# A change to a kernel

A Trainium2 kernel in raw Bass. Each change is traced through the code before it is run; then its result is given, and at the end why.

## The inputs

From the reference program:

~~~python
kernel_name = 'mk_prb_d1_jaxref_r4_488456'
_drawn_inputs = setup_inputs
def setup_inputs(seed: int=0):
    np.random.seed(seed)
    _w = jnp.asarray
    def _L0_attn_setup():
        import jax, jax.numpy as jnp
        import numpy as np
        B, L, D = (4, 1024, 256)
        LN_EPS = 1e-05
        SCAN_EPS = 1e-08
        key = jax.random.key(seed)
        ks = jax.random.split(key, 5)
        s = 1.0 / np.sqrt(D)
        return {'X': jax.random.normal(ks[0], (B, L, D), dtype=jnp.float32), 'Wa': jax.random.normal(ks[1], (D, D), dtype=jnp.float32) * s, 'ba': jnp.zeros((D,), dtype=jnp.float32), 'Wb': jax.random.normal(ks[2], (D, D), dtype=jnp.float32) * s, 'bb': jnp.zeros((D,), dtype=jnp.float32), 'Wc': jax.random.normal(ks[3], (D, D), dtype=jnp.float32) * s, 'bc': jnp.zeros((D,), dtype=jnp.float32), 'gamma': jnp.ones((D,), dtype=jnp.float32), 'beta': jnp.zeros((D,), dtype=jnp.float32), 'h0': jax.random.normal(ks[4], (1, D), dtype=jnp.float32)}
    _L0_attn_in = _L0_attn_setup()
    def _L0_ffn_setup():
        import jax, jax.numpy as jnp
        import numpy as np
        EMB = 256
        FF = 4 * EMB
        def _ternary(w):
            scale = jnp.maximum(jnp.mean(jnp.abs(w)), 1e-08)
            w_t = jnp.clip(jnp.round(w / scale), -1.0, 1.0)
            return w + jax.lax.stop_gradient(w_t - w)
        key = jax.random.key(seed)
        kx, k1, k2, kb1, kb2 = jax.random.split(key, 5)
        x = jax.random.normal(kx, (4, 512, EMB), dtype=jnp.float32)
        lim1 = 1.0 / np.sqrt(EMB)
        lim2 = 1.0 / np.sqrt(FF)
        W1 = jax.random.uniform(k1, (FF, EMB), jnp.float32, -lim1, lim1)
        b1 = jax.random.uniform(kb1, (FF,), jnp.float32, -lim1, lim1)
        W2 = jax.random.uniform(k2, (EMB, FF), jnp.float32, -lim2, lim2)
        b2 = jax.random.uniform(kb2, (EMB,), jnp.float32, -lim2, lim2)
        return {'x': x, 'W1': W1, 'b1': b1, 'W2': W2, 'b2': b2}
    _L0_ffn_in = _L0_ffn_setup()
    _d = {'L0_attn_X': _L0_attn_in['X'], 'L0_attn_Wa': _L0_attn_in['Wa'], 'L0_attn_ba': _L0_attn_in['ba'], 'L0_attn_Wb': _L0_attn_in['Wb'], 'L0_attn_bb': _L0_attn_in['bb'], 'L0_attn_Wc': _L0_attn_in['Wc'], 'L0_attn_bc': _L0_attn_in['bc'], 'L0_attn_gamma': _L0_attn_in['gamma'], 'L0_attn_beta': _L0_attn_in['beta'], 'L0_attn_h0': _L0_attn_in['h0'], 'L0_ffn_W1': _L0_ffn_in['W1'], 'L0_ffn_b1': _L0_ffn_in['b1'], 'L0_ffn_W2': _L0_ffn_in['W2'], 'L0_ffn_b2': _L0_ffn_in['b2']}
    _x0 = _d['L0_attn_X']
    _d['L0_attn_X'] = jax.random.normal(jax.random.fold_in(jax.random.key(seed), 1), (4, 1024, 256), dtype=_x0.dtype)
    del _x0
    return _d
def setup_inputs(seed=0):
    import zlib
    import numpy as np
    out = dict(_drawn_inputs(seed))
    spreads = {'L0_attn_ba': (0.0, 0.8),
     'L0_attn_bb': (0.0, 2.0),
     'L0_attn_bc': (0.0, 2.0),
     'L0_attn_gamma': (1.0, 0.6),
     'L0_attn_beta': (0.0, 0.8)}
    factors = {'L0_attn_Wa': 8.0,
     'L0_attn_Wb': 8.0,
     'L0_attn_Wc': 8.0,
     'L0_attn_h0': 39.373,
     'L0_ffn_b1': 24.272,
     'L0_ffn_b2': 64.0}
    for name, (base, spread) in spreads.items():
        noise = np.random.default_rng([zlib.crc32(name.encode()), seed]).standard_normal(out[name].shape)
        drawn = base * np.exp(spread * noise) if base else spread * noise
        out[name] = jnp.asarray(drawn.astype(out[name].dtype))
    for name, factor in factors.items():
        out[name] = (out[name] * factor).astype(out[name].dtype)
    return out
~~~

## The kernel

This version passes the check below. Parts that the changes do not touch are left out, as marked.

~~~python
from contextlib import ExitStack
import concourse.bass as bass
from concourse import mybir
P = 128
ALU = mybir.AluOpType
ACT = mybir.ActivationFunctionType
AXIS = mybir.AxisListType
F32 = mybir.dt.float32
F16 = mybir.dt.float16
LN_EPS = 1e-5
SCAN_EPS = 1e-8
TERNARY_EPS = 1e-8
ROW_SCALE = 2.0**10
WEIGHT_SCALE = 2.0**6
PROJ_SCALE = ROW_SCALE * WEIGHT_SCALE
LOG_FLOOR = 2.0**-63
ROUNDER = 1.5 * 2.0**23
G_BUFFERS = 4
PIECES = 4
def build(nc, X, Wa, ba, Wb, bb, Wc, bc, gamma, beta, h0, W1, b1, W2, b2, out):
    TILES, L, D = X.shape
    FF = W1.shape[0]
    SUBS = L // P
    KB = D // P
    FB = FF // P
    HALF = L // 2
    HSUBS = SUBS // 2
    NPROJ = 3 * KB
    BN = 6
    PAIRS = SUBS // 2
    assert L == 1024 and KB == 2 and FB == 8 and D == 2 * P and FF == L and TILES >= 3
    PROJ_BIAS, STATE0, B2, B1 = 0, NPROJ, NPROJ + KB, NPROJ + 2 * KB
    NPAR = B1 + FB
    x_rows = X.rearrange("b (s p) d -> p b s d", p=P)
    out_rows = out.rearrange("b (s p) d -> p b s d", p=P)
    with ExitStack() as ctx:
        def sb(name, shape, dt=F32):
            return ctx.enter_context(nc.sbuf_tensor(name, shape, dt))
        def sem(name):
            return ctx.enter_context(nc.semaphore(name))
        slot = [ctx.enter_context(nc.psum_tensor(f"slot{i}", [P, L], F32)) for i in range(4)]
# ... lines 42 to 48 left out
        x_hi = sb("x_hi", [P, SUBS, KB, P], F16)
# ... lines 50 to 52 left out
        gate = [sb(f"gate{i}", [P, KB, L]) for i in range(2)]
        keep = sb("keep", [P, KB, L])
        state = sb("state", [P, KB, L])
# ... lines 56 to 70 left out
        averager = sb("averager", [P, P])
        log_floor = sb("log_floor", [P, 1])
        gamma_rows = sb("gamma_rows", [KB, P])
        beta_rows = sb("beta_rows", [P, D])
        beta_terms = sb("beta_terms", [P, NPROJ, D], F16)
        beta_sums = sb("beta_sums", [P, NPROJ])
        par_rows = sb("par_rows", [NPAR, P])
        par = sb("par", [P, NPAR])
        bias_proj = sb("bias_proj", [P, NPROJ])
        bias_scaled = sb("bias_scaled", [P, NPROJ])
        gamma_scaled = sb("gamma_scaled", [P, KB])
        state0_scaled = sb("state0_scaled", [P, KB])
        abs_sums = sb("abs_sums", [P, 2])
        scales = sb("scales", [P, 2])
        per_scale = sb("per_scale", [P, 2])
# ... lines 86 to 89 left out
        w2T = sb("w2T", [P, FB, D], F16)
        def flat(t, a, b):
            return t[:, a:b, :].rearrange("p a b -> p (a b)")
        w_proj = flat(gelu, 0, 2)[:, 0:NPROJ * D].rearrange("p (j d) -> p j d", d=D)
        w1_rows = flat(g_hi, 0, 4).bitcast(F32)
        w1_tern = flat(g_lo, 0, 2)
        magnitudes = flat(g_lo, 4, 6)
        w2_rows = flat(gate[1], 0, 2)
        w2_tern = flat(g_lo, 6, 8)
        piece_loaded = [sem(f"piece_loaded{i}") for i in range(PIECES)]
        x_loaded = [sem(f"x_loaded{i}") for i in range(TILES)]
        gamma_loaded = sem("gamma_loaded")
        beta_loaded = sem("beta_loaded")
        par_loaded = sem("par_loaded")
        proj_loaded = [sem(f"proj_loaded{i}") for i in range(3)]
        w1_loaded = sem("w1_loaded")
        w2_loaded = sem("w2_loaded")
        out_stored = sem("out_stored")
        pool_consts = sem("pool_consts")
# ... lines 109 to 112 left out
        par_turned = sem("par_turned")
        par_ready = sem("par_ready")
        proj_turned = sem("proj_turned")
        proj_hi = sem("proj_hi")
        proj_lo = sem("proj_lo")
        beta_summed = sem("beta_summed")
        bias_summed = sem("bias_summed")
        bias_ready = sem("bias_ready")
        abs_summed = sem("abs_summed")
        mean_abs = sem("mean_abs")
        mean_floored = sem("mean_floored")
# ... lines 124 to 142 left out
        x_turned = sem("x_turned")
        x_hi_first = sem("x_hi_first")
        x_lo_first = sem("x_lo_first")
# ... lines 146 to 155 left out
        decay_done = sem("decay_done")
        log_done = sem("log_done")
        keep_done = sem("keep_done")
        in_summed = sem("in_summed")
        read_summed = sem("read_summed")
        term_done = sem("term_done")
        state_done = sem("state_done")
# ... lines 163 to 171 left out
        def tile_rows(t, first, n):
            at = (t * SUBS + first) * D
            return rows[:, at:at + n * D]
        def gate_slot(t, e):
            return slot[e] if t == 0 else slot[2 + e]
        in_slot, read_slot = slot[2], slot[3]
        x_turn_slot = (slot[3], slot[1])
        def pair_sums(i):
            return slot[i // 2][:, i % 2 * HALF:(i % 2 + 1) * HALF]
        @block.sync
        def _(sp):
# ... lines 183 to 208 left out
            def turn_x_hi(t):
                turn_x_part(t, x_hi_rows, x_hi, x_hi_made, x_hi_turned)
            def turn_x_lo(t):
                turn_x_part(t, x_lo_rows, x_lo, x_lo_made, x_lo_turned)
# ... lines 213 to 231 left out
            for t in range(TILES):
                for i in range(PAIRS):
                    store(t, i)
                if t + 2 < TILES:
                    turn_z(t + 2)
                    turn_x_hi(t + 2)
                    turn_x_lo(t + 2)
            sp.wait_ge(out_stored, 16 * PAIRS * TILES)
        @block.gpsimd
        def _(pool):
            nc.gpsimd.memset(ident[:], 0.0).then_inc(ident_started, 1)
            pool.wait_ge(ident_started, 1)
            nc.gpsimd.affine_select(out=ident[:], in_=ident[:], compare_op=ALU.not_equal, fill=1.0,
                                    base=0, pattern=[[-1, P]], channel_multiplier=1).then_inc(ident_made, 1)
            nc.gpsimd.memset(minus_half[:], -0.5).then_inc(pool_consts, 1)
            nc.gpsimd.memset(averager[:], 1.0 / (FF * D)).then_inc(pool_consts, 1)
            nc.gpsimd.memset(log_floor[:], LOG_FLOOR).then_inc(pool_consts, 1)
            def norm_rsqrts(t, c, done):
                pool.wait_ge(moments_done, done)
                nc.gpsimd.tensor_tensor(rsqrts[:, t, :, c], with_eps[:, t, :, c], minus_half[:, :, c],
                                        ALU.pow).then_inc(rsqrts_done, 1)
            def second_norm(t):
# ... lines 254 to 260 left out
                for s in range(SUBS):
                    nc.gpsimd.tensor_scalar(zn[:, s, :], tile_rows(t, s, 1), minus_mean[:, t, s:s + 1],
                                            rsqrts[:, t, 1, s:s + 1], ALU.add, ALU.mult).then_inc(zn_done, 1)
            def residuals(t):
                pool.wait_ge(shifts_done, 4 * t + 4)
# ... lines 266 to 314 left out
        def _(act):
            act.dma_start(gamma_rows[:], gamma.rearrange("(k p) -> k p", p=P)).then_inc(gamma_loaded, 16)
            act.dma_start(w_proj[:, 0:KB, :], Wa.rearrange("(k p) d -> p k d", p=P)).then_inc(proj_loaded[0], 16)
            act.dma_start(beta_rows[:], beta.rearrange("(a d) -> a d", a=1).broadcast_to([P, D])
                          ).then_inc(beta_loaded, 16)
            for at, v in ((PROJ_BIAS, ba), (PROJ_BIAS + KB, bb), (PROJ_BIAS + 2 * KB, bc),
                          (STATE0, h0.rearrange("a d -> (a d)")), (B2, b2), (B1, b1)):
                n = v.shape[0] // P
                act.dma_start(par_rows[at:at + n, :], v.rearrange("(k p) -> k p", p=P)).then_inc(par_loaded, 16)
            act.wait_ge(pool_consts, 3)
            nc.scalar.activation(table_probe[:], log_floor[:], ACT.Sigmoid)
            def high_weights(src, j0, j1, n):
                act.wait_ge(proj_turned, n)
                width = (j1 - j0) * P
                for k in range(KB):
                    nc.scalar.activation(w_hi[:, k, j0 * P:j1 * P], src[:, k * width:(k + 1) * width], ACT.Copy,
                                         scale=gamma_scaled[:, k:k + 1]).then_inc(proj_hi, 1)
            def high_first(h, turned, src, dst, done):
                act.wait_ge(turned, h + 1)
                nc.scalar.activation(dst[:, h * HSUBS:(h + 1) * HSUBS].rearrange("p s k q -> p (s k q)"), src[:], ACT.Copy,
                                     scale=ROW_SCALE).then_inc(done, 1)
            def magnitude_sums(m, w, loaded):
                act.wait_ge(loaded, 16)
                if m:
                    act.wait_ge(abs_summed, m)
                nc.scalar.activation(magnitudes, w, ACT.Abs, accum_out=abs_sums[:, m:m + 1]).then_inc(abs_summed, 1)
            act.wait_ge(gamma_ready, 1)
            high_weights(slot[0], 0, KB, 1)
            high_first(0, z_turned, slot[2], z_hi[0], z_hi_first)
# ... lines 344 to 347 left out
            def gates(t):
                for e in range(KB):
                    act.wait_ge(gate_summed, KB * t + e + 1)
                    if t == 1:
                        act.wait_ge(w2_ternary, 2)
                    if t >= 2:
                        act.wait_ge(state_done, KB * (t - 2) + e + 1)
                    nc.scalar.activation(gate[t % 2][:, e, :], gate_slot(t, e)[:], ACT.Sigmoid, bias=bias_proj[:, e:e + 1],
                                         scale=1.0 / PROJ_SCALE).then_inc(gate_done, 1)
            def logs(t):
                for e in range(KB):
                    act.wait_ge(decay_done, KB * t + e + 1)
                    nc.scalar.activation(keep[:, e, :], keep[:, e, :], ACT.Ln, bias=log_floor[:, 0:1],
                                         scale=1.0 / SCAN_EPS).then_inc(log_done, 1)
            def keeps(t):
                for e in range(KB):
                    act.wait_ge(log_done, KB * t + e + 1)
                    nc.scalar.activation(keep[:, e, :], keep[:, e, :], ACT.Sigmoid).then_inc(keep_done, 1)
            def high_z(t):
                act.wait_ge(zn_done, SUBS * t + SUBS)
                if t >= 2:
                    act.wait_ge(z_hi_turned, 16 * (t - 1))
                nc.scalar.activation(z_hi_rows[:], zn[:].rearrange("p s d -> p (s d)"), ACT.Copy,
                                     scale=ROW_SCALE).then_inc(z_hi_made, 1)
            def high_x(t):
                act.wait_ge(xn_done, SUBS * t + SUBS)
                if t >= 2:
                    act.wait_ge(x_hi_turned, 16 * (t - 1))
                    act.wait_ge(x_lo_made, t - 1)
                nc.scalar.activation(x_hi_rows[:], xn[:].rearrange("p s d -> p (s d)"), ACT.Copy,
                                     scale=ROW_SCALE).then_inc(x_hi_made, 1)
            def g_high(t, f):
                act.wait_ge(gelu_done, FB * t + f + 1)
                if t >= 1 and f == 0:
                    act.wait_ge(down_summed, PAIRS * t)
                nc.scalar.copy(g_hi[:, f, :], gelu[:, f % G_BUFFERS, :]).then_inc(g_hi_done, 1)
            def mixed(t, e):
                act.wait_ge(read_done, KB * t + e + 1)
                nc.scalar.activation(state[:, e, :], state[:, e, :], ACT.Identity, bias=par[:, B2 + e:B2 + e + 1],
                                     scale=1.0 / (PROJ_SCALE * PROJ_SCALE)).then_inc(mixed_done, 1)
            act.wait_ge(bias_summed, 1)
            gates(0)
            high_first(0, x_turned, x_turn_slot[0], x_hi, x_hi_first)
            logs(0)
            high_first(1, x_turned, x_turn_slot[1], x_hi, x_hi_first)
            keeps(0)
            act.wait_ge(beta_summed, NPROJ)
            for t in range(TILES):
                for f in range(FB):
                    act.wait_ge(up_summed, FB * t + f + 1)
                    n = FB * t + f - G_BUFFERS + 1
                    if n > 0:
                        act.wait_ge(g_lo_done, n)
                    nc.scalar.activation(gelu[:, f % G_BUFFERS, :], slot[f % 2][:], ACT.Gelu,
                                         bias=par[:, B1 + f:B1 + f + 1], scale=1.0 / ROW_SCALE).then_inc(gelu_done, 1)
                    if f >= 1:
                        g_high(t, f - 1)
                    if t == 0 and f == 2:
                        high_z(1)
                    if t + 1 < TILES and f == (5 if t == 0 else 2):
                        high_x(t + 1)
                    if f == 4:
                        mixed(t, 0)
                g_high(t, FB - 1)
                mixed(t, 1)
                if t + 1 < TILES:
                    gates(t + 1)
                    logs(t + 1)
                    keeps(t + 1)
                if t + 2 < TILES:
                    high_z(t + 2)
        @block.tensor
        def _(pe):
            def half_subs(half):
                return slice(half * HSUBS, (half + 1) * HSUBS)
            def turn_weights(dst, i0, i1):
                n = (i1 - i0) * KB
                for i in range(i0, i1):
                    pe.wait_ge(proj_loaded[i], 16)
                for k in range(KB):
                    for j in range(n):
                        mm = nc.tensor.transpose(dst[:, (k * n + j) * P:(k * n + j + 1) * P],
                                                 w_proj[:, i0 * KB + j, k * P:(k + 1) * P], ident[:])
                mm.then_inc(proj_turned, 1)
            def turn_half(h, src, dst, turned):
                for s in range(HSUBS):
                    for k in range(KB):
                        mm = nc.tensor.transpose(dst[:, (s * KB + k) * P:(s * KB + k + 1) * P],
                                                 src[:, h * HSUBS + s, k * P:(k + 1) * P], ident[:])
                mm.then_inc(turned, 1)
            def average_magnitude(m, dst):
                pe.wait_ge(abs_summed, m + 1)
                nc.tensor.matmul(dst, averager[:], abs_sums[:, m:m + 1], start=True, stop=True).then_inc(mean_abs, 1)
            def project(t, dst, j):
                hi, lo = z_hi[t % 2], z_lo[t % 2]
                passes = [(w, z, k) for w, z in ((w_hi, hi), (w_lo, hi), (w_hi, lo)) for k in range(KB)]
                for n, (w, z, k) in enumerate(passes):
                    for half in range(2):
                        c = slice(half * HALF, (half + 1) * HALF)
                        mm = nc.tensor.matmul(dst[:, c], w[:, k, j * P:(j + 1) * P], z[:, half_subs(half), k, :],
                                              start=(n == 0), stop=(n == len(passes) - 1))
                return mm
            def project_gates_half(h):
                for e in range(KB):
                    c = slice(h * HALF, (h + 1) * HALF)
                    for n, (w, z) in enumerate(((w_hi, z_hi[0]), (w_lo, z_hi[0]), (w_hi, z_lo[0]))):
                        if n == 2:
                            pe.wait_ge(z_lo_first, h + 1)
                        for k in range(KB):
                            mm = nc.tensor.matmul(slot[e][:, c], w[:, k, e * P:(e + 1) * P], z[:, half_subs(h), k, :],
                                                  start=(n == 0 and k == 0), stop=(n == 2 and k == KB - 1))
                    if h == 1:
                        mm.then_inc(gate_summed, 1)
            def keep_warm(n):
                still = averager[:].bitcast(F16)
                for _ in range(n):
                    nc.tensor.matmul(slot[3][:, 0:D], still[:, 0:P], still, start=True, stop=True)
            pe.wait_ge(ident_made, 1)
            pe.wait_ge(gamma_loaded, 16)
            nc.tensor.transpose(slot[0][:, HALF:HALF + KB], gamma_rows[:], ident[0:KB, 0:KB]).then_inc(gamma_turned, 1)
            pe.wait_ge(pool_consts, 2)
            keep_warm(16)
            turn_weights(slot[0], 0, 1)
            keep_warm(8)
            pe.wait_ge(par_loaded, 16 * 6)
            nc.tensor.transpose(slot[1][:, 0:NPAR], par_rows[:], ident[0:NPAR, 0:NPAR]).then_inc(par_turned, 1)
            pe.wait_ge(rsqrts_done, 1)
            keep_warm(12)
            for h in range(2):
                pe.wait_ge(zn_done, HSUBS * (h + 1))
                turn_half(h, zn, slot[2 + h], z_turned)
            pe.wait_ge(proj_lo, KB)
            pe.wait_ge(par_ready, 1)
            pe.wait_ge(z_hi_first, 1)
            project_gates_half(0)
            turn_weights(slot[2], 1, 3)
            pe.wait_ge(z_hi_first, 2)
            pe.wait_ge(z_lo_first, 2)
            average_magnitude(0, slot[3][:, 0:1])
            project_gates_half(1)
            pe.wait_ge(xn_done, HSUBS)
            pe.wait_ge(mean_floored, 1)
            turn_half(0, xn, x_turn_slot[0], x_turned)
            pe.wait_ge(proj_lo, 2 * KB)
            project(0, in_slot, KB).then_inc(in_summed, 1)
            pe.wait_ge(gate_done, 1)
            average_magnitude(1, slot[0][:, HALF:HALF + 1])
            pe.wait_ge(x_lo_first, 1)
            project(0, read_slot, 2 * KB).then_inc(read_summed, 1)
            pe.wait_ge(gate_done, 2)
            pe.wait_ge(xn_done, SUBS)
            turn_half(1, xn, x_turn_slot[1], x_turned)
            def up(t, f):
                if f < 2:
                    if t == 0:
                        pe.wait_ge(w1_turned, 32)
                        pe.wait_ge(x_lo_first, 2)
                        if f == 0:
                            pe.wait_ge(decay_done, KB)
                            pe.wait_ge(mean_floored, 2)
                    else:
                        pe.wait_ge(x_hi_turned, 16 * t)
                        pe.wait_ge(x_lo_turned, 16 * t)
                        pe.wait_ge(out_done, PAIRS * (t - 1) + 2 * (f + 1))
                else:
                    pe.wait_ge(gelu_done, FB * t + f - 1)
                dst = slot[f % 2]
                for k in range(KB):
                    for n, xs in enumerate((x_hi, x_lo)):
                        for half in range(2):
                            c = slice(half * HALF, (half + 1) * HALF)
                            mm = nc.tensor.matmul(dst[:, c], w1T[:, f, k, :], xs[:, half_subs(half), k, :],
                                                  start=(k == 0 and n == 0), stop=(k == KB - 1 and n == 1))
                mm.then_inc(up_summed, 1)
            def turn_mixed(s):
                for e in range(KB):
# ... lines 524 to 527 left out
            def down(s, f, g):
                return nc.tensor.matmul(pair_sums(s // 2)[:, s % 2 * D:(s % 2 + 1) * D], g[:, f, s * P:(s + 1) * P],
                                        w2T[:, f, :], start=(g is g_hi and f == 0 and s % 2 == 0), stop=False,
                                        skip_group_check=True)
            def project_in(t, e):
                if e == 0:
                    pe.wait_ge(decay_done, KB * t + KB)
                else:
                    pe.wait_ge(state_done, KB * t + 1)
                project(t, in_slot, KB + e).then_inc(in_summed, 1)
            def project_read(t, e):
                if e == 0:
                    pe.wait_ge(gate_done, KB * t + 2)
                else:
                    pe.wait_ge(read_done, KB * t + 1)
                project(t, read_slot, 2 * KB + e).then_inc(read_summed, 1)
            def project_gates(t):
                pe.wait_ge(z_hi_turned, 16 * t)
                pe.wait_ge(z_lo_turned, 16 * t)
                for e in range(KB):
                    pe.wait_ge((state_done, read_done)[e], KB * t)
                    project(t, gate_slot(t, e), e).then_inc(gate_summed, 1)
            for t in range(TILES):
                for f in range(FB):
# ... lines 552 to 556 left out
                    elif f == (3 if t == 0 else 5):
                        project_in(t, 1)
                        project_read(t, 1)
                if t < TILES - 1:
                    project_gates(t + 1)
                if t == 0:
                    pe.wait_ge(w2_turned, 16 * KB)
# ... lines 564 to 566 left out
                        pe.wait_ge(g_hi_done, FB * t + f + 1)
                        for s in range(h * HSUBS, (h + 1) * HSUBS):
                            down(s, f, g_hi)
                pe.wait_ge(g_lo_done, FB * t + FB)
                for s in range(SUBS):
                    for f in range(FB):
                        down(s, f, g_lo)
# ... lines 574 to 576 left out
                    if s % 2 == 1:
                        mm.then_inc(down_summed, 1)
        @block.vector
        def _(dve):
            ALL = slice(0, SUBS)
            def statistics(t, s0=0, s1=SUBS):
                for s in range(s0, s1):
                    if t == 0:
                        if s % (SUBS // PIECES) == 0:
                            dve.wait_ge(piece_loaded[s // (SUBS // PIECES)], 16)
                    elif s == 0:
                        dve.wait_ge(x_loaded[t], 16)
                    nc.vector.bn_stats(bn[:, s, :], tile_rows(t, s, 1)).then_inc(bn_done, 1)
            def moments(t, g, done, c=ALL):
                dve.wait_ge(bn_done, done)
                nc.vector.tensor_tensor(mean_gap[:, c], bn[:, c, 1], bn[:, c, 4], ALU.subtract).then_inc(halves_done, 1)
                nc.vector.tensor_tensor(mean_sum[:, c], bn[:, c, 1], bn[:, c, 4], ALU.add).then_inc(halves_done, 1)
                nc.vector.tensor_tensor(square_sum[:, c], bn[:, c, 2], bn[:, c, 5], ALU.add).then_inc(halves_done, 1)
                dve.wait_ge(halves_done, 4 * g + 1)
                nc.vector.scalar_tensor_tensor(gap_square[:, c], mean_gap[:, c], 0.25, mean_gap[:, c],
                                               ALU.mult, ALU.mult).then_inc(halves_done, 1)
                dve.wait_ge(halves_done, 4 * g + 2)
                nc.vector.tensor_scalar(minus_mean[:, t, c], mean_sum[:, c], -0.5, None,
                                        ALU.mult).then_inc(moments_done, 1)
                dve.wait_ge(halves_done, 4 * g + 4)
                nc.vector.scalar_tensor_tensor(var[:, t, c], square_sum[:, c], 1.0 / D, gap_square[:, c],
                                               ALU.mult, ALU.add).then_inc(moments_done, 1)
                dve.wait_ge(moments_done, 4 * g + 2)
                nc.vector.tensor_scalar(with_eps[:, t, 0, c], var[:, t, c], LN_EPS, None,
                                        ALU.add).then_inc(moments_done, 1)
                dve.wait_ge(moments_done, 4 * g + 3)
                nc.vector.scalar_tensor_tensor(with_eps[:, t, 1, c], with_eps[:, t, 0, c], LN_EPS, var[:, t, c],
                                               ALU.mult, ALU.add).then_inc(moments_done, 1)
            def norm(dst, which, t, s, done):
                nc.vector.tensor_scalar(dst[:, s, :], tile_rows(t, s, 1), minus_mean[:, t, s:s + 1],
                                        rsqrts[:, t, which, s:s + 1], ALU.add, ALU.mult).then_inc(done, 1)
            def shifts(t):
                dve.wait_ge(rsqrts_done, t + 2)
                nc.vector.tensor_scalar(growth[:, t, :], rsqrts[:, t, 0, :], 1.0, None, ALU.add).then_inc(shifts_done, 1)
                nc.vector.tensor_tensor(shift[:, t, :], minus_mean[:, t, :], rsqrts[:, t, 0, :],
                                        ALU.mult).then_inc(shifts_done, 1)
                dve.wait_ge(shifts_done, 4 * t + 1)
                nc.vector.reciprocal(per_growth[:, t, :], growth[:, t, :]).then_inc(shifts_done, 1)
                dve.wait_ge(shifts_done, 4 * t + 3)
                nc.vector.tensor_tensor(shift[:, t, :], shift[:, t, :], per_growth[:, t, :],
                                        ALU.mult).then_inc(shifts_done, 1)
            def first_norm(t):
                dve.wait_ge(rsqrts_done, t + 2)
                if t == 1:
                    dve.wait_ge(x_turned, 2)
                else:
                    dve.wait_ge(x_hi_made, t - 1)
                    dve.wait_ge(x_lo_made, t - 1)
                for s in range(SUBS):
                    norm(xn, 0, t, s, xn_done)
            def low_weights(src, j0, j1, n):
                width = (j1 - j0) * P
                for k in range(KB):
                    dve.wait_ge(proj_hi, n + (KB if width < HALF else k + 1))
                    nc.vector.scalar_tensor_tensor(w_lo[:, k, j0 * P:j1 * P], src[:, k * width:(k + 1) * width],
                                                   gamma_scaled[:, k:k + 1], w_hi[:, k, j0 * P:j1 * P],
                                                   ALU.mult, ALU.subtract).then_inc(proj_lo, 1)
            def low_first(h, hi, lo, src, hi_done, done):
                dve.wait_ge(hi_done, h + 1)
                c = slice(h * HSUBS, (h + 1) * HSUBS)
                nc.vector.scalar_tensor_tensor(lo[:, c].rearrange("p s k q -> p (s k q)"), src[:], ROW_SCALE,
                                               hi[:, c].rearrange("p s k q -> p (s k q)"),
                                               ALU.mult, ALU.subtract).then_inc(done, 1)
            def low_rows(lo, hi, of, made, made_count, turned, turned_count, done):
                dve.wait_ge(made, made_count)
                if turned_count > 0:
                    dve.wait_ge(turned, turned_count)
                nc.vector.scalar_tensor_tensor(lo[:], of[:].rearrange("p s d -> p (s d)"), ROW_SCALE, hi[:],
                                               ALU.mult, ALU.subtract).then_inc(done, 1)
            def low_z(t):
                low_rows(z_lo_rows, z_hi_rows, zn, z_hi_made, t, z_lo_turned, 16 * (t - 1), z_lo_made)
            def low_x(t):
                dve.wait_ge(xn_done, SUBS * t + SUBS)
                low_rows(x_lo_rows, x_hi_rows, xn, x_hi_made, t, x_lo_turned, 16 * (t - 1), x_lo_made)
            def beta_dots(j0, j1):
                for j in range(j0, j1):
                    if j % KB == 0:
                        dve.wait_ge(proj_loaded[j // KB], 16)
                    nc.vector.scalar_tensor_tensor(beta_terms[:, j, :], w_proj[:, j, :], 1.0, beta_rows[:],
                                                   ALU.mult, ALU.mult,
                                                   accum_out=beta_sums[:, j:j + 1]).then_inc(beta_summed, 1)
            def biases(n, j0, j1):
                dve.wait_ge(beta_summed, j1)
                dve.wait_ge(par_ready, 1)
                nc.vector.tensor_tensor(bias_proj[:, j0:j1], beta_sums[:, j0:j1], par[:, PROJ_BIAS + j0:PROJ_BIAS + j1],
                                        ALU.add).then_inc(bias_summed, 1)
                if n == 1:
                    dve.wait_ge(bias_summed, 2)
                    nc.vector.tensor_scalar(bias_scaled[:, j0:j1], bias_proj[:, j0:j1], PROJ_SCALE, None,
                                            ALU.mult).then_inc(bias_ready, 1)
            def scale(m, mean):
                dve.wait_ge(mean_abs, m + 1)
                nc.vector.tensor_scalar(scales[:, m:m + 1], mean, TERNARY_EPS, None, ALU.max).then_inc(mean_floored, 1)
                dve.wait_ge(mean_floored, m + 1)
                nc.vector.reciprocal(per_scale[:, m:m + 1], scales[:, m:m + 1]).then_inc(scale_ready, 1)
            def place_zero(t):
                dve.wait_ge(gate_done, KB * t + 1)
                nc.vector.memset(gate_slot(t, 0)[:, 0:1], 0.0).then_inc(zero_placed, 1)
                dve.wait_ge(zero_placed, t + 1)
            def decay(t, e):
                dve.wait_ge(gate_done, KB * t + e + 1)
                if t >= 1:
                    dve.wait_ge(term_done, KB * (t - 1) + e + 1)
                nc.vector.tensor_tensor_scan(keep[:, e, :], gate[t % 2][:, e, :],
                                             gate_slot(t, 0)[:, 0:1].broadcast_to([P, L]), 1.0,
                                             ALU.mult, ALU.add).then_inc(decay_done, 1)
            def term(t, e):
                n = KB * t + e + 1
                dve.wait_ge(in_summed, n)
                dve.wait_ge(keep_done, n)
                nc.vector.scalar_tensor_tensor(in_slot[:], in_slot[:], bias_scaled[:, KB + e:KB + e + 1],
                                               keep[:, e, :], ALU.add, ALU.mult).then_inc(term_done, 1)
            def advance(t, e):
                n = KB * t + e + 1
                dve.wait_ge(term_done, n)
                if t >= 1:
                    dve.wait_ge(down_summed, PAIRS * t)
                nc.vector.tensor_tensor_scan(state[:, e, :], gate[t % 2][:, e, :], in_slot[:],
                                             state0_scaled[:, e:e + 1], ALU.mult, ALU.add).then_inc(state_done, 1)
            def read(t, e):
                n = KB * t + e + 1
                dve.wait_ge(state_done, n)
                dve.wait_ge(read_summed, n)
                nc.vector.scalar_tensor_tensor(state[:, e, :], read_slot[:],
                                               bias_scaled[:, 2 * KB + e:2 * KB + e + 1], state[:, e, :],
                                               ALU.add, ALU.mult).then_inc(read_done, 1)
            def finish(t, i):
                dve.wait_ge(down_summed, PAIRS * t + i + 1)
                dve.wait_ge(residual_done, SUBS * t + 2 * i + 2)
                r = tile_rows(t, 2 * i, 2)
                nc.vector.tensor_tensor(r, pair_sums(i), r, ALU.add).then_inc(out_done, 1)
            dve.wait_ge(gamma_turned, 1)
            nc.vector.tensor_scalar(gamma_scaled[:], slot[0][:, HALF:HALF + KB], WEIGHT_SCALE, None,
                                    ALU.mult).then_inc(gamma_ready, 1)
            for h in range(2):
                statistics(0, h * HSUBS, (h + 1) * HSUBS)
# ... lines 718 to 721 left out
                    norm(zn, 1, 0, s, zn_done)
                if h == 0:
                    low_weights(slot[0], 0, KB, 0)
            dve.wait_ge(par_turned, 1)
            nc.vector.tensor_copy(par[:], slot[1][:, 0:NPAR]).then_inc(par_ready, 1)
            low_first(0, z_hi[0], z_lo[0], slot[2], z_hi_first, z_lo_first)
            dve.wait_ge(beta_loaded, 16)
            beta_dots(0, KB)
            low_first(1, z_hi[0], z_lo[0], slot[3], z_hi_first, z_lo_first)
            biases(0, 0, KB)
            scale(0, slot[3][:, 0:1])
            low_weights(slot[2], KB, NPROJ, KB)
            place_zero(0)
            decay(0, 0)
            low_first(0, x_hi, x_lo, x_turn_slot[0], x_hi_first, x_lo_first)
            scale(1, slot[0][:, HALF:HALF + 1])
            decay(0, 1)
            low_first(1, x_hi, x_lo, x_turn_slot[1], x_hi_first, x_lo_first)
            statistics(1)
            moments(1, 2, 2 * SUBS)
            beta_dots(KB, NPROJ)
            biases(1, KB, NPROJ)
            nc.vector.tensor_scalar(state0_scaled[:], par[:, STATE0:STATE0 + KB], PROJ_SCALE, None,
                                    ALU.mult).then_inc(bias_ready, 1)
            shifts(0)
            dve.wait_ge(bias_ready, 2)
            for t in range(TILES):
                if t >= 1:
# ... lines 750 to 753 left out
                    read(0, 0)
                if t + 1 < TILES:
                    first_norm(t + 1)
                    shifts(t + 1)
                    low_z(t + 1)
                if t >= 1:
                    term(t, 0)
                    advance(t, 0)
                    read(t, 0)
                    if t + 1 < TILES:
                        low_x(t + 1)
                term(t, 1)
                advance(t, 1)
                read(t, 1)
                if t == 0:
                    low_x(1)
                if t + 2 < TILES:
                    statistics(t + 2)
                    moments(t + 2, t + 3, SUBS * (t + 3))
                if t + 1 < TILES:
# ... lines 774 to 779 left out
_INS = ["L0_attn_X", "L0_attn_Wa", "L0_attn_ba", "L0_attn_Wb", "L0_attn_bb", "L0_attn_Wc", "L0_attn_bc",
        "L0_attn_gamma", "L0_attn_beta", "L0_attn_h0", "L0_ffn_W1", "L0_ffn_b1", "L0_ffn_W2", "L0_ffn_b2"]
def kernel(**inputs):
# ... lines 783 to 788 left out
    for name in _INS:
        a = _np.ascontiguousarray(inputs[name])
        arrays[f"in_{name}_dram"] = a
        args.append(nc.dram_tensor(f"in_{name}_dram", a.shape, _mybir.dt.from_np(a.dtype), kind="ExternalInput").ap())
    shape = inputs["L0_attn_X"].shape
    args.append(nc.dram_tensor("out_dram", shape, _mybir.dt.float32, kind="ExternalOutput").ap())
# ... lines 795 to 798 left out
~~~

## The check

Each version is built for the chip and then run in the instruction-level simulator with its race detector on. The run must end, and the outputs must be finite and agree with the reference within bounds. A version can fail by a data race, a semaphore race, a deadlock, NaN or inf, wrong values, a read of memory that it has not written, or a refusal by the build. The simulator fills memory that was never written with NaN and refuses most reads of bytes that still belong to an earlier tile. The race detector takes semaphore waits and drains, with what follows from them, as order. Queue order serves between TensorE's matmuls and transposes, except in the row-tile case below; on another engine it does not order a compute instruction's write after an earlier compute instruction's read, whatever the distance. It also counts as data races, when nothing orders them, two engines on one PSUM bank and 32-partition quadrant, reads included; two matmuls from different row tiles of one tiling mode into one bank and quadrant; and two Pool instructions in which different Q7 cores both read or both write the same 16 partitions, the cores being counted from each operand's start partition. A wait on an engine's compute instruction covers its earlier compute instructions. Most reads of SBUF or PSUM bytes last written under another tensor's name are refused, padding included.

## Change 1, to the kernel above

~~~diff
--- before.py
+++ after.py
@@ -29,7 +29,7 @@
     BN = 6
     PAIRS = SUBS // 2
     assert L == 1024 and KB == 2 and FB == 8 and D == 2 * P and FF == L and TILES >= 3
-    PROJ_BIAS, STATE0, B2, B1 = 0, NPROJ, NPROJ + KB, NPROJ + 2 * KB
+    PROJ_BIAS, STATE0, B2, BETA, B1 = 0, NPROJ, NPROJ + KB, NPROJ + 2 * KB, NPROJ + 3 * KB
     NPAR = B1 + FB
     x_rows = X.rearrange("b (s p) d -> p b s d", p=P)
     out_rows = out.rearrange("b (s p) d -> p b s d", p=P)
@@ -71,15 +71,13 @@
         averager = sb("averager", [P, P])
         log_floor = sb("log_floor", [P, 1])
         gamma_rows = sb("gamma_rows", [KB, P])
-        beta_rows = sb("beta_rows", [P, D])
-        beta_terms = sb("beta_terms", [P, NPROJ, D], F16)
-        beta_sums = sb("beta_sums", [P, NPROJ])
         par_rows = sb("par_rows", [NPAR, P])
         par = sb("par", [P, NPAR])
-        bias_proj = sb("bias_proj", [P, NPROJ])
+        par_scaled = sb("par_scaled", [P, NPROJ + KB])
+        bias_gate = sb("bias_gate", [P, KB])
         bias_scaled = sb("bias_scaled", [P, NPROJ])
         gamma_scaled = sb("gamma_scaled", [P, KB])
-        state0_scaled = sb("state0_scaled", [P, KB])
+        ones = sb("ones", [P, 1])
         abs_sums = sb("abs_sums", [P, 2])
         scales = sb("scales", [P, 2])
         per_scale = sb("per_scale", [P, 2])
@@ -96,10 +94,10 @@
         magnitudes = flat(g_lo, 4, 6)
         w2_rows = flat(gate[1], 0, 2)
         w2_tern = flat(g_lo, 6, 8)
+        w_beta = flat(state, 0, 2)[:, 0:NPROJ * D].rearrange("p (k n) -> p k n", k=KB)
         piece_loaded = [sem(f"piece_loaded{i}") for i in range(PIECES)]
         x_loaded = [sem(f"x_loaded{i}") for i in range(TILES)]
         gamma_loaded = sem("gamma_loaded")
-        beta_loaded = sem("beta_loaded")
         par_loaded = sem("par_loaded")
         proj_loaded = [sem(f"proj_loaded{i}") for i in range(3)]
         w1_loaded = sem("w1_loaded")
@@ -115,8 +113,9 @@
         proj_turned = sem("proj_turned")
         proj_hi = sem("proj_hi")
         proj_lo = sem("proj_lo")
+        par_scaled_made = sem("par_scaled_made")
+        beta_weighted = sem("beta_weighted")
         beta_summed = sem("beta_summed")
-        bias_summed = sem("bias_summed")
         bias_ready = sem("bias_ready")
         abs_summed = sem("abs_summed")
         mean_abs = sem("mean_abs")
@@ -246,6 +245,7 @@
             nc.gpsimd.memset(minus_half[:], -0.5).then_inc(pool_consts, 1)
             nc.gpsimd.memset(averager[:], 1.0 / (FF * D)).then_inc(pool_consts, 1)
             nc.gpsimd.memset(log_floor[:], LOG_FLOOR).then_inc(pool_consts, 1)
+            nc.gpsimd.memset(ones[:], 1.0).then_inc(pool_consts, 1)
             def norm_rsqrts(t, c, done):
                 pool.wait_ge(moments_done, done)
                 nc.gpsimd.tensor_tensor(rsqrts[:, t, :, c], with_eps[:, t, :, c], minus_half[:, :, c],
@@ -315,10 +315,8 @@
         def _(act):
             act.dma_start(gamma_rows[:], gamma.rearrange("(k p) -> k p", p=P)).then_inc(gamma_loaded, 16)
             act.dma_start(w_proj[:, 0:KB, :], Wa.rearrange("(k p) d -> p k d", p=P)).then_inc(proj_loaded[0], 16)
-            act.dma_start(beta_rows[:], beta.rearrange("(a d) -> a d", a=1).broadcast_to([P, D])
-                          ).then_inc(beta_loaded, 16)
             for at, v in ((PROJ_BIAS, ba), (PROJ_BIAS + KB, bb), (PROJ_BIAS + 2 * KB, bc),
-                          (STATE0, h0.rearrange("a d -> (a d)")), (B2, b2), (B1, b1)):
+                          (STATE0, h0.rearrange("a d -> (a d)")), (B2, b2), (BETA, beta), (B1, b1)):
                 n = v.shape[0] // P
                 act.dma_start(par_rows[at:at + n, :], v.rearrange("(k p) -> k p", p=P)).then_inc(par_loaded, 16)
             act.wait_ge(pool_consts, 3)
@@ -352,13 +350,12 @@
                         act.wait_ge(w2_ternary, 2)
                     if t >= 2:
                         act.wait_ge(state_done, KB * (t - 2) + e + 1)
-                    nc.scalar.activation(gate[t % 2][:, e, :], gate_slot(t, e)[:], ACT.Sigmoid, bias=bias_proj[:, e:e + 1],
+                    nc.scalar.activation(gate[t % 2][:, e, :], gate_slot(t, e)[:], ACT.Sigmoid, bias=bias_gate[:, e:e + 1],
                                          scale=1.0 / PROJ_SCALE).then_inc(gate_done, 1)
-            def logs(t):
-                for e in range(KB):
-                    act.wait_ge(decay_done, KB * t + e + 1)
-                    nc.scalar.activation(keep[:, e, :], keep[:, e, :], ACT.Ln, bias=log_floor[:, 0:1],
-                                         scale=1.0 / SCAN_EPS).then_inc(log_done, 1)
+            def log(t, e):
+                act.wait_ge(decay_done, KB * t + e + 1)
+                nc.scalar.activation(keep[:, e, :], keep[:, e, :], ACT.Ln, bias=log_floor[:, 0:1],
+                                     scale=1.0 / SCAN_EPS).then_inc(log_done, 1)
             def keeps(t):
                 for e in range(KB):
                     act.wait_ge(log_done, KB * t + e + 1)
@@ -385,13 +382,12 @@
                 act.wait_ge(read_done, KB * t + e + 1)
                 nc.scalar.activation(state[:, e, :], state[:, e, :], ACT.Identity, bias=par[:, B2 + e:B2 + e + 1],
                                      scale=1.0 / (PROJ_SCALE * PROJ_SCALE)).then_inc(mixed_done, 1)
-            act.wait_ge(bias_summed, 1)
+            act.wait_ge(bias_ready, 1)
             gates(0)
-            high_first(0, x_turned, x_turn_slot[0], x_hi, x_hi_first)
-            logs(0)
-            high_first(1, x_turned, x_turn_slot[1], x_hi, x_hi_first)
+            for h in range(2):
+                high_first(h, x_turned, x_turn_slot[h], x_hi, x_hi_first)
+                log(0, h)
             keeps(0)
-            act.wait_ge(beta_summed, NPROJ)
             for t in range(TILES):
                 for f in range(FB):
                     act.wait_ge(up_summed, FB * t + f + 1)
@@ -402,17 +398,21 @@
                                          bias=par[:, B1 + f:B1 + f + 1], scale=1.0 / ROW_SCALE).then_inc(gelu_done, 1)
                     if f >= 1:
                         g_high(t, f - 1)
-                    if t == 0 and f == 2:
+                    if t == 0 and f == 4:
                         high_z(1)
-                    if t + 1 < TILES and f == (5 if t == 0 else 2):
+                    if 1 <= t < TILES - 1 and f == 2:
                         high_x(t + 1)
-                    if f == 4:
+                    if t >= 1 and f == 4:
                         mixed(t, 0)
                 g_high(t, FB - 1)
+                if t == 0:
+                    high_x(1)
+                    mixed(0, 0)
                 mixed(t, 1)
                 if t + 1 < TILES:
                     gates(t + 1)
-                    logs(t + 1)
+                    for e in range(KB):
+                        log(t + 1, e)
                     keeps(t + 1)
                 if t + 2 < TILES:
                     high_z(t + 2)
@@ -438,6 +438,13 @@
             def average_magnitude(m, dst):
                 pe.wait_ge(abs_summed, m + 1)
                 nc.tensor.matmul(dst, averager[:], abs_sums[:, m:m + 1], start=True, stop=True).then_inc(mean_abs, 1)
+            def sum_beta(dst, j0, j1):
+                pe.wait_ge(beta_weighted, KB if j0 == 0 else 2 * KB)
+                for j in range(j0, j1):
+                    for k in range(KB):
+                        mm = nc.tensor.matmul(dst[:, j - j0:j - j0 + 1], w_beta[:, k, j * P:(j + 1) * P], ones[:],
+                                              start=(k == 0), stop=(k == KB - 1))
+                mm.then_inc(beta_summed, 1)
             def project(t, dst, j):
                 hi, lo = z_hi[t % 2], z_lo[t % 2]
                 passes = [(w, z, k) for w, z in ((w_hi, hi), (w_lo, hi), (w_hi, lo)) for k in range(KB)]
@@ -465,11 +472,11 @@
             pe.wait_ge(ident_made, 1)
             pe.wait_ge(gamma_loaded, 16)
             nc.tensor.transpose(slot[0][:, HALF:HALF + KB], gamma_rows[:], ident[0:KB, 0:KB]).then_inc(gamma_turned, 1)
-            pe.wait_ge(pool_consts, 2)
+            pe.wait_ge(pool_consts, 4)
             keep_warm(16)
             turn_weights(slot[0], 0, 1)
             keep_warm(8)
-            pe.wait_ge(par_loaded, 16 * 6)
+            pe.wait_ge(par_loaded, 16 * 7)
             nc.tensor.transpose(slot[1][:, 0:NPAR], par_rows[:], ident[0:NPAR, 0:NPAR]).then_inc(par_turned, 1)
             pe.wait_ge(rsqrts_done, 1)
             keep_warm(12)
@@ -477,6 +484,7 @@
                 pe.wait_ge(zn_done, HSUBS * (h + 1))
                 turn_half(h, zn, slot[2 + h], z_turned)
             pe.wait_ge(proj_lo, KB)
+            pe.wait_ge(beta_weighted, KB)
             pe.wait_ge(par_ready, 1)
             pe.wait_ge(z_hi_first, 1)
             project_gates_half(0)
@@ -484,19 +492,23 @@
             pe.wait_ge(z_hi_first, 2)
             pe.wait_ge(z_lo_first, 2)
             average_magnitude(0, slot[3][:, 0:1])
+            sum_beta(slot[3][:, KB:2 * KB], 0, KB)
             project_gates_half(1)
             pe.wait_ge(xn_done, HSUBS)
             pe.wait_ge(mean_floored, 1)
+            pe.wait_ge(bias_ready, 1)
             turn_half(0, xn, x_turn_slot[0], x_turned)
             pe.wait_ge(proj_lo, 2 * KB)
+            pe.wait_ge(beta_weighted, 2 * KB)
             project(0, in_slot, KB).then_inc(in_summed, 1)
             pe.wait_ge(gate_done, 1)
             average_magnitude(1, slot[0][:, HALF:HALF + 1])
-            pe.wait_ge(x_lo_first, 1)
-            project(0, read_slot, 2 * KB).then_inc(read_summed, 1)
             pe.wait_ge(gate_done, 2)
             pe.wait_ge(xn_done, SUBS)
             turn_half(1, xn, x_turn_slot[1], x_turned)
+            sum_beta(slot[0][:, HALF + KB:HALF + NPROJ], KB, NPROJ)
+            pe.wait_ge(x_lo_first, 1)
+            project(0, read_slot, 2 * KB).then_inc(read_summed, 1)
             def up(t, f):
                 if f < 2:
                     if t == 0:
@@ -505,6 +517,7 @@
                         if f == 0:
                             pe.wait_ge(decay_done, KB)
                             pe.wait_ge(mean_floored, 2)
+                            pe.wait_ge(bias_ready, 2)
                     else:
                         pe.wait_ge(x_hi_turned, 16 * t)
                         pe.wait_ge(x_lo_turned, 16 * t)
@@ -557,7 +570,7 @@
                     elif f == (3 if t == 0 else 5):
                         project_in(t, 1)
                         project_read(t, 1)
-                if t < TILES - 1:
+                if 1 <= t < TILES - 1:
                     project_gates(t + 1)
                 if t == 0:
                     pe.wait_ge(w2_turned, 16 * KB)
@@ -567,6 +580,8 @@
                         pe.wait_ge(g_hi_done, FB * t + f + 1)
                         for s in range(h * HSUBS, (h + 1) * HSUBS):
                             down(s, f, g_hi)
+                if t == 0:
+                    project_gates(1)
                 pe.wait_ge(g_lo_done, FB * t + FB)
                 for s in range(SUBS):
                     for f in range(FB):
@@ -653,22 +668,19 @@
             def low_x(t):
                 dve.wait_ge(xn_done, SUBS * t + SUBS)
                 low_rows(x_lo_rows, x_hi_rows, xn, x_hi_made, t, x_lo_turned, 16 * (t - 1), x_lo_made)
-            def beta_dots(j0, j1):
-                for j in range(j0, j1):
-                    if j % KB == 0:
-                        dve.wait_ge(proj_loaded[j // KB], 16)
-                    nc.vector.scalar_tensor_tensor(beta_terms[:, j, :], w_proj[:, j, :], 1.0, beta_rows[:],
-                                                   ALU.mult, ALU.mult,
-                                                   accum_out=beta_sums[:, j:j + 1]).then_inc(beta_summed, 1)
-            def biases(n, j0, j1):
-                dve.wait_ge(beta_summed, j1)
-                dve.wait_ge(par_ready, 1)
-                nc.vector.tensor_tensor(bias_proj[:, j0:j1], beta_sums[:, j0:j1], par[:, PROJ_BIAS + j0:PROJ_BIAS + j1],
-                                        ALU.add).then_inc(bias_summed, 1)
-                if n == 1:
-                    dve.wait_ge(bias_summed, 2)
-                    nc.vector.tensor_scalar(bias_scaled[:, j0:j1], bias_proj[:, j0:j1], PROJ_SCALE, None,
-                                            ALU.mult).then_inc(bias_ready, 1)
+            def weigh_beta(src, j0, j1):
+                width = (j1 - j0) * P
+                for k in range(KB):
+                    nc.vector.tensor_scalar(w_beta[:, k, j0 * P:j1 * P], src[:, k * width:(k + 1) * width],
+                                            par[:, BETA + k:BETA + k + 1], None, ALU.mult).then_inc(beta_weighted, 1)
+            def bias_of_gate(sums):
+                dve.wait_ge(beta_summed, 1)
+                nc.vector.tensor_tensor(bias_gate[:], sums, par[:, PROJ_BIAS:PROJ_BIAS + KB],
+                                        ALU.add).then_inc(bias_ready, 1)
+            def biases_scaled(sums):
+                dve.wait_ge(beta_summed, 2)
+                nc.vector.scalar_tensor_tensor(bias_scaled[:, KB:NPROJ], sums, PROJ_SCALE, par_scaled[:, KB:NPROJ],
+                                               ALU.mult, ALU.add).then_inc(bias_ready, 1)
             def scale(m, mean):
                 dve.wait_ge(mean_abs, m + 1)
                 nc.vector.tensor_scalar(scales[:, m:m + 1], mean, TERNARY_EPS, None, ALU.max).then_inc(mean_floored, 1)
@@ -697,7 +709,7 @@
                 if t >= 1:
                     dve.wait_ge(down_summed, PAIRS * t)
                 nc.vector.tensor_tensor_scan(state[:, e, :], gate[t % 2][:, e, :], in_slot[:],
-                                             state0_scaled[:, e:e + 1], ALU.mult, ALU.add).then_inc(state_done, 1)
+                                             par_scaled[:, STATE0 + e:STATE0 + e + 1], ALU.mult, ALU.add).then_inc(state_done, 1)
             def read(t, e):
                 n = KB * t + e + 1
                 dve.wait_ge(state_done, n)
@@ -722,28 +734,28 @@
                     norm(zn, 1, 0, s, zn_done)
                 if h == 0:
                     low_weights(slot[0], 0, KB, 0)
-            dve.wait_ge(par_turned, 1)
-            nc.vector.tensor_copy(par[:], slot[1][:, 0:NPAR]).then_inc(par_ready, 1)
+                    dve.wait_ge(par_turned, 1)
+                    nc.vector.tensor_copy(par[:], slot[1][:, 0:NPAR]).then_inc(par_ready, 1)
+            dve.wait_ge(par_ready, 1)
+            weigh_beta(slot[0], 0, KB)
             low_first(0, z_hi[0], z_lo[0], slot[2], z_hi_first, z_lo_first)
-            dve.wait_ge(beta_loaded, 16)
-            beta_dots(0, KB)
+            nc.vector.tensor_scalar(par_scaled[:], par[:, PROJ_BIAS:STATE0 + KB], PROJ_SCALE, None,
+                                    ALU.mult).then_inc(par_scaled_made, 1)
             low_first(1, z_hi[0], z_lo[0], slot[3], z_hi_first, z_lo_first)
-            biases(0, 0, KB)
             scale(0, slot[3][:, 0:1])
+            bias_of_gate(slot[3][:, KB:2 * KB])
             low_weights(slot[2], KB, NPROJ, KB)
+            weigh_beta(slot[2], KB, NPROJ)
             place_zero(0)
             decay(0, 0)
             low_first(0, x_hi, x_lo, x_turn_slot[0], x_hi_first, x_lo_first)
             scale(1, slot[0][:, HALF:HALF + 1])
             decay(0, 1)
+            dve.wait_ge(par_scaled_made, 1)
+            biases_scaled(slot[0][:, HALF + KB:HALF + NPROJ])
             low_first(1, x_hi, x_lo, x_turn_slot[1], x_hi_first, x_lo_first)
             statistics(1)
             moments(1, 2, 2 * SUBS)
-            beta_dots(KB, NPROJ)
-            biases(1, KB, NPROJ)
-            nc.vector.tensor_scalar(state0_scaled[:], par[:, STATE0:STATE0 + KB], PROJ_SCALE, None,
-                                    ALU.mult).then_inc(bias_ready, 1)
-            shifts(0)
             dve.wait_ge(bias_ready, 2)
             for t in range(TILES):
                 if t >= 1:
@@ -754,9 +766,10 @@
                     read(0, 0)
                 if t + 1 < TILES:
                     first_norm(t + 1)
-                    shifts(t + 1)
-                    low_z(t + 1)
                 if t >= 1:
+                    if t + 1 < TILES:
+                        shifts(t + 1)
+                        low_z(t + 1)
                     term(t, 0)
                     advance(t, 0)
                     read(t, 0)
@@ -766,7 +779,10 @@
                 advance(t, 1)
                 read(t, 1)
                 if t == 0:
+                    low_z(1)
                     low_x(1)
+                    shifts(0)
+                    shifts(1)
                 if t + 2 < TILES:
                     statistics(t + 2)
                     moments(t + 2, t + 3, SUBS * (t + 3))
~~~

### Trace

1. The diff, in order:
- Constants: `BETA`=10, `B1`=12, so `NPAR`=20.
- Tensors: `beta_rows`, `beta_terms`, `beta_sums`, `bias_proj` and `state0_scaled` go. `par_scaled` [128,8], `bias_gate` [128,2] and `ones` [128,1] come.
- View `w_beta` over the first 1536 columns of flat `state`.
- Semaphores: `beta_loaded` and `bias_summed` go; `par_scaled_made` and `beta_weighted` come; `beta_summed` now counts PE work.
- Pool: a fourth `pool_consts` increment, for `ones`.
- ACT: one beta row DMA (seven in all); gates wait on `bias_ready` 1; logs split per e; `high_z(1)` at f 4; `high_x(1)` and `mixed(0, 0)` after the t=0 loop.
- PE: new `sum_beta` into `slot[3][:, 2:4]` and `slot[0][:, 514:518]`; the first `project(0, read_slot, ...)` moves after `turn_half(1)`; `project_gates(1)` moves after the high down pass.
- DVE: `weigh_beta`, `bias_of_gate`, `biases_scaled`; `par` copied earlier; `shifts(0)`, `shifts(1)` and `low_z(1)` later.

2. Parameter indices. Rows are 0..5 projection biases, 6..7 h0, 8..9 b2, 10..11 beta, 12..19 b1: 20 rows. Seven DMAs add 112, and PE waits `16 * 7`. `par[:, PROJ_BIAS:STATE0 + KB]` is columns 0..7, eight, matching `par_scaled`. `par_scaled[:, STATE0 + e]` is 6 or 7. The indices agree.

3. `w_beta` shape and arithmetic. 1536 columns split into k=2 by n=768; `j * P:(j + 1) * P` ends at 768 for j=5. `slot[0]` holds transposed weights with the input channel on partitions, laid out k·256 + j·128, and `weigh_beta` reads `k * width` with width 256. For `slot[2]` width is 512, filling both banks. Each weighted column meets `ones`, so the output is sum over d of W[j,d]·beta[d]: the right dot product, fp32 by fp32. `PROJ_SCALE` is applied once to sums and once through `par_scaled`. Values hold.

4. Is `ones` written before use? PE waits `pool_consts` 4 before `keep_warm(16)`, ahead of every `sum_beta`. ACT still waits 3, which covers `log_floor`, the third of the increments in program order on Pool.

5. Can `state` be overwritten while PE reads `w_beta`? The first printed state write is `advance`. Before the tile loop DVE runs `biases_scaled`, which waits `beta_summed` 2, given by the last matmul of the second `sum_beta`. That closes it. The second `weigh_beta` writes columns 256..767 of each k, while the first `sum_beta` reads 0..255: disjoint.

6. Are PSUM sources of `weigh_beta` kept? `slot[0]` is overwritten by `project_gates_half(0)`, now behind `pe.wait_ge(beta_weighted, KB)`, i.e. 2. `slot[2]` is overwritten by `project(0, in_slot, KB)`, behind `beta_weighted` 4. Both are covered.

7. Does PE's first wait on `beta_weighted` lock up? DVE needs `par_turned`, which PE gives before its `rsqrts_done` wait. `low_weights` needs `proj_hi`, from ACT after `turn_weights(slot[0], 0, 1)`, also earlier. No cycle here.

8. Bank of the first `sum_beta`. Each slot is 1024 fp32, 4 KiB, two banks; columns 0, 2 and 3 of `slot[3]` are all in its first bank. PE order is:
`average_magnitude(0, slot[3][:, 0:1])`, whose matmul increments `mean_abs` to 1;
`sum_beta(slot[3][:, KB:2 * KB], 0, KB)`, four matmuls into columns 2..3.
Column 0's data survives the start flags: per the Trainium skill's PSUM page, a first matmul clears written-bits rather than data. The j groups run one after the other, so sums are not broken either.

9. Who reads that bank meanwhile? DVE runs `scale(0, slot[3][:, 0:1])`: `dve.wait_ge(mean_abs, m + 1)`, i.e. 1, then a `tensor_scalar` reading column 0 across all 128 partitions. As soon as `mean_abs` is 1 this read is free to start. What holds the `sum_beta` matmuls until it has finished? Their only wait is `pe.wait_ge(beta_weighted, KB)`, already met before `project_gates_half(0)`. The read's completion is `mean_floored` 1, and PE waits for that only after `project_gates_half(1)`: `pe.wait_ge(mean_floored, 1)`. So PE does not wait for the reader.

10. Does the opposite order hold, with `sum_beta` finished before the read? DVE waits `beta_summed` 1 only in `bias_of_gate`, which follows `scale(0, ...)`. Before `scale` DVE has `low_first(1, ...)`, whose `z_lo_first` 2 releases PE, and then only `mean_abs` 1, attached to the earlier matmul. Neither direction exists. A TensorE write and a VectorE read share one bank and every quadrant. The Trainium skill's PSUM page says such pairs need guarding by bank and quadrant even at disjoint columns; disjoint columns do not save it. Previously `project_gates_half(1)` came next, using slots 0 and 1, and the first later write to `slot[3]` sat behind `mean_floored` 1.

11. The second site. `average_magnitude(1, slot[0][:, 512:513])` gives `mean_abs` 2; `scale(1, ...)` reads that column. PE then waits `gate_done` 2 and `xn_done` 8, turns into `slot[1]`, and writes `slot[0][:, 514:518]`, in the same second bank. `beta_weighted` 4 comes from DVE work before `scale(1)`; PE waits for `mean_floored` 2 only in `up(0, 0)`. The same kind of pair is unordered. `place_zero` and `decay` touch column 0, the other bank, so they do not meet these writes.

12. Later reads of the sums. `bias_of_gate` is guarded by `beta_summed` 1, and `turn_half(0)` waits `bias_ready` 1. `biases_scaled` waits `beta_summed` 2, and `up` waits `bias_ready` 2. Sound.

13. Reordering in tile 0. `project(0, read_slot, ...)` still waits `x_lo_first` 1, reachable on DVE before `biases_scaled`. `project_gates(1)` writes slots 2 and 3 and waits `state_done` 2 and `read_done` 2, while printed `down` uses slots 0 and 1. The late `shifts(0)` matters to `residuals`, whose place in the Pool order is left out; nothing is concluded from it. Bodies of the PE and Pool helpers left out do not bear on step 10.

14. Forecast. The strongest finding is the unordered bank access between the first `sum_beta` and `scale(0)`, near the start on every schedule; the second site repeats it. Any hidden Pool cycle would lie later. A data race is expected first.

Verdict before the run: it fails with a data race (chance of passing: 5 in 100).

### Result

The version failed with a data race.

~~~text
PsumBankConflict: PSUM bank conflict (core 0): DVE READ(slot3) and the earlier PE WRITE(slot3) both use PSUM bank 6, partitions 0-31, and nothing orders them: the earlier instruction is PE instruction #83 and engine DVE is only synchronized with PE instructions through #79.
Prior Instruction I-726 :  PE Matmult out=[dt.float32@slot3_set+3:[[1024, 128], [1, 1]]] in=[dt.float32@ones_set:[[1, 128], [1, 1]], dt.float32@state_set+896:[[2048, 128], [1, 128]]] start_tensor_calc=False stop_tensor_calc=True tile_size=(128, 128) tile_position=(0, 0)  update:S[beta_summed]++1
Current Instruction I-2098 : DVE TensorScalarPtr wait:S[mean_abs]>=1 out=[dt.float32@scales_set:[[2, 128], [1, 1]]] in=[dt.float32@slot3_set:[[1024, 128], [1, 1]], 0.00000001] op0=AluOpType.max reverse0=False op1=AluOpType.bypass reverse1=False apply_transpose=False is_tensor_scalar_addr=False is_scalar_tensor_tensor=False is_tensor_tensor_scan=False negate_second_output=False  update:S[mean_floored]++1
~~~

## Trying a fix

Steps 9 and 10 found it: `scale(0)` reads `slot3` on `mean_abs` 1, covering PE #79, while #83, column 3 from `state_set+896` (j=1, k=1), is the last `sum_beta` matmul. Step 11's twin needs the same repair: each `sum_beta` must wait for its `mean_floored` count.

~~~diff
--- before.py
+++ after.py
@@ -493,4 +493,5 @@
             pe.wait_ge(z_lo_first, 2)
             average_magnitude(0, slot[3][:, 0:1])
+            pe.wait_ge(mean_floored, 1)
             sum_beta(slot[3][:, KB:2 * KB], 0, KB)
             project_gates_half(1)
@@ -507,4 +508,5 @@
             pe.wait_ge(xn_done, SUBS)
             turn_half(1, xn, x_turn_slot[1], x_turned)
+            pe.wait_ge(mean_floored, 2)
             sum_beta(slot[0][:, HALF + KB:HALF + NPROJ], KB, NPROJ)
             pe.wait_ge(x_lo_first, 1)
~~~

`mean_floored` is incremented by the read itself, so both bank pairs become ordered. Each `scale` needs only PE work issued before the new wait, and `scale(1)` precedes the DVE wait for `beta_summed` 2, so no cycle arises. No count or space changes. The remaining risk is a hidden second fault: `shifts(0)` now follows `low_z(1)` and `low_x(1)`, and the Pool order around `residuals(0)` is left out. A pass is likely. Chance of passing: 80 in 100.

The patched version passed the check.

The pass confirms that the waits are reachable and that no second fault shows in the simulator; the patched version was not run on a chip. It cures the fault: each `sum_beta` now follows the read through `mean_floored`. PE gives up issuing the first `sum_beta` and `project_gates_half(1)` beside the read in `scale(0, ...)`. The later wait for `mean_floored` 1 is now redundant. The second hunk was not tested alone, so its need is not proven by a run.

## Why change 1 failed

The rule is in the message and in the Trainium skill's PSUM page: two engines on one bank and quadrant must be ordered, disjoint columns included. The old kernel followed the mean with matmuls into slots 0 and 1; its next write to `slot[3]` sat behind the wait for the read.

On a chip an overlap raises the collision error and may spoil the read; whether the two overlap in time is not run.

The trace in hindsight. The forecast was right. Steps 9 and 10 decided it: neither direction between the `sum_beta` matmuls and `scale(0, ...)` has a wait, and the message confirms it. Step 11's second site is not named by the message, so it is likely and not run; the patched version orders it too, with its own wait. Step 13 left the late `shifts(0)` open against the left-out `residuals`, and the patch does not touch it; the pass shows no deadlock there in the simulator.

To carry over. When a matmul is added behind one whose semaphore already releases a VectorE or ScalarE read, check whether the added write falls in the bank and quadrant being read, even at other columns. If it does, either the read must also wait for the added write, or the added write must wait for the read itself or for something ordered after the read.
